# A change to a kernel

A Trainium2 kernel in Tile for eight cores. Each change is traced through the code before it is run; then its result is given, and at the end why.

## The inputs

From the reference program:

~~~python
kernel_name = 'mk_sandwich_d1_jaxref_r8_29403e'
_drawn_inputs = setup_float32
def setup_float32(seed: int=0):
    np.random.seed(seed)
    _w = jnp.asarray
    def _L0_attn_setup():
        import jax, jax.numpy as jnp
        import numpy as np
        import math
        B, L, D, H = (32, 64, 512, 32)
        HD = D // H
        key = jax.random.key(0)
        ks = jax.random.split(key, 9)
        s = 1.0 / math.sqrt(D)
        return {'x': jax.random.normal(ks[0], (B, L, D), jnp.float32), 'Wq': jax.random.normal(ks[1], (D, D), jnp.float32) * s, 'bq': jax.random.normal(ks[2], (D,), jnp.float32) * s, 'Wk': jax.random.normal(ks[3], (D, D), jnp.float32) * s, 'bk': jax.random.normal(ks[4], (D,), jnp.float32) * s, 'Wv': jax.random.normal(ks[5], (D, D), jnp.float32) * s, 'bv': jax.random.normal(ks[6], (D,), jnp.float32) * s, 'Wo': jax.random.normal(ks[7], (D, D), jnp.float32) * s, 'bo': jax.random.normal(ks[8], (D,), jnp.float32) * s}
    _L0_attn_in = _L0_attn_setup()
    def _L0_ffn_setup():
        import jax, jax.numpy as jnp
        import numpy as np
        THRESH_FACTOR = 0.7
        def _bitlinear(x, w, scale):
            w_abs = jnp.abs(w)
            thr = jnp.mean(w_abs) * THRESH_FACTOR
            wq = jnp.sign(w) * (w_abs > thr).astype(w.dtype)
            w_scaled = wq * scale
            return jnp.einsum('bsd,od->bso', x, w_scaled)
        key = jax.random.key(0)
        k1, k2, k3, k4 = jax.random.split(key, 4)
        dim, hidden = (512, 2048)
        x = jax.random.normal(k1, (2, 256, dim), dtype=jnp.float32)
        gate_w = jax.random.normal(k2, (hidden, dim), dtype=jnp.float32) / np.sqrt(dim)
        up_w = jax.random.normal(k3, (hidden, dim), dtype=jnp.float32) / np.sqrt(dim)
        down_w = jax.random.normal(k4, (dim, hidden), dtype=jnp.float32) / np.sqrt(hidden)
        return {'x': x, 'gate_w': gate_w, 'gate_scale': jnp.ones((hidden, 1), jnp.float32), 'up_w': up_w, 'up_scale': jnp.ones((hidden, 1), jnp.float32), 'down_w': down_w, 'down_scale': jnp.ones((dim, 1), jnp.float32)}
    _L0_ffn_in = _L0_ffn_setup()
    _d = {'L0_attn_x': _L0_attn_in['x'], 'L0_attn_Wq': _L0_attn_in['Wq'], 'L0_attn_bq': _L0_attn_in['bq'], 'L0_attn_Wk': _L0_attn_in['Wk'], 'L0_attn_bk': _L0_attn_in['bk'], 'L0_attn_Wv': _L0_attn_in['Wv'], 'L0_attn_bv': _L0_attn_in['bv'], 'L0_attn_Wo': _L0_attn_in['Wo'], 'L0_attn_bo': _L0_attn_in['bo'], 'L0_ffn_gate_w': _L0_ffn_in['gate_w'], 'L0_ffn_gate_scale': _L0_ffn_in['gate_scale'], 'L0_ffn_up_w': _L0_ffn_in['up_w'], 'L0_ffn_up_scale': _L0_ffn_in['up_scale'], 'L0_ffn_down_w': _L0_ffn_in['down_w'], 'L0_ffn_down_scale': _L0_ffn_in['down_scale']}
    _x0 = _d['L0_attn_x']
    _d['L0_attn_x'] = jax.random.normal(jax.random.fold_in(jax.random.key(0), 1), (2, 512, 512), dtype=_x0.dtype)
    del _x0
    return _d
def setup_float32(seed=0):
    import zlib
    import numpy as np
    out = dict(_drawn_inputs(seed))
    spreads = {'L0_ffn_gate_scale': (1.0, 0.2),
     'L0_ffn_up_scale': (1.0, 0.2),
     'L0_ffn_down_scale': (1.0, 0.2)}
    factors = {}
    for name, (base, spread) in spreads.items():
        noise = np.random.default_rng([zlib.crc32(name.encode()), seed]).standard_normal(out[name].shape)
        drawn = base * np.exp(spread * noise) if base else spread * noise
        out[name] = jnp.asarray(drawn.astype(out[name].dtype))
    for name, factor in factors.items():
        out[name] = (out[name] * factor).astype(out[name].dtype)
    return out
def setup_inputs():
    return {k: jnp.asarray(v).astype(jnp.bfloat16) for k, v in setup_float32(0).items()}
~~~

## The kernel

This version passes the check below. Parts that the changes do not touch are left out, as marked.

~~~python
import concourse.bass as bass
from concourse import mybir
BF = mybir.dt.bfloat16
F32 = mybir.dt.float32
I32 = mybir.dt.int32
ET = mybir.EngineType
ALU = mybir.AluOpType
ACTF = mybir.ActivationFunctionType
AX = mybir.AxisListType
RG = [list(range(8))]
ALL = ("core_a", "core_b", "hbm")
HG = ("core_b", "hbm")
BIG = -1.0e30
SAFE = 75.0
def input_shard_spec():
    return {
        "L0_attn_x": (None, ALL, None),
        "L0_attn_Wq": (HG, None), "L0_attn_bq": (HG,),
        "L0_attn_Wk": (HG, None), "L0_attn_bk": (HG,),
        "L0_attn_Wv": (HG, None), "L0_attn_bv": (HG,),
        "L0_attn_Wo": (ALL, None),
        "L0_ffn_gate_w": (ALL, None),
        "L0_ffn_up_w": (ALL, None), "L0_ffn_up_scale": (ALL, None),
        "L0_ffn_down_w": (None, ALL),
    }
def kernel(tc, ins, outs):
    nc = tc.nc
    out = outs[0]
    V, A, T, G, S = nc.vector, nc.scalar, nc.tensor, nc.gpsimd, nc.sync
# ... lines 30 to 36 left out
    ):
        man = tc.manual_schedule(engines={ET.Pool, ET.SP, ET.PE, ET.Activation, ET.DVE})
        man.__enter__()
        x = sb.tile([128, 512], BF, name="x")
        S.dma_start(out=x[:], in_=ins["L0_attn_x"].rearrange("b t d -> (b t) d"))
        A.preload_act_table_set("natural_log_exp_and_others")
        wqkv = sb.tile([128, 3, 512], BF, name="wqkv")
        for i, n in enumerate(("Wk", "Wq", "Wv")):
            S.dma_start(out=wqkv[:, i, :], in_=ins["L0_attn_" + n][:, :])
        gw = sb.tile([128, 2, 512], BF, name="gw")
        S.dma_start(out=gw[:], in_=ins["L0_ffn_gate_w"].rearrange("(t p) d -> p t d", p=128))
        uw = sb.tile([128, 2, 512], BF, name="uw")
        S.dma_start(out=uw[:], in_=ins["L0_ffn_up_w"].rearrange("(t p) d -> p t d", p=128))
        dw = sb.tile([128, 4, 256], BF, name="dw")
        S.dma_start(out=dw[:], in_=ins["L0_ffn_down_w"].rearrange("(t p) d -> p t d", p=128))
        vecs = cp.tile([128, 1], BF, name="vecs")
        with nc.allow_non_contiguous_dma("small vector"):
            S.dma_start(out=vecs[:, 0:1], in_=ins["L0_attn_bq"].rearrange("(p o) -> p o", o=1))
        bvr = cp.tile([1, 128], BF, name="bvr")
        S.dma_start(out=bvr[:], in_=ins["L0_attn_bv"].rearrange("(o d) -> o d", o=1))
        wo = sb.tile([64, 512], BF, name="wo")
        S.dma_start(out=wo[:], in_=ins["L0_attn_Wo"][:, :])
        gsr = cp.tile([16, 128], BF, name="gsr")
        S.dma_start(out=gsr[:], in_=ins["L0_ffn_gate_scale"].rearrange("(r p) o -> r (p o)", p=128))
        usb = cp.tile([128, 2], BF, name="usb")
        with nc.allow_non_contiguous_dma("small vector"):
            S.dma_start(out=usb[:], in_=ins["L0_ffn_up_scale"].rearrange("(t p) o -> p (t o)", p=128))
        scd = cp.tile([128, 512], BF, name="scd")
        S.dma_start(out=scd[:], in_=ins["L0_ffn_down_scale"].rearrange("h o -> (o h)").partition_broadcast(128))
        bor = cp.tile([1, 512], BF, name="bor")
        S.dma_start(out=bor[:], in_=ins["L0_attn_bo"].rearrange("(o d) -> o d", o=1))
        xh = []
        for h in range(2):
            t = sb.tile([64, 512], BF, name="xh%d" % h)
            for b in range(2):
                S.dma_start(out=t[32 * b:32 * b + 32, :], in_=ins["L0_attn_x"][b, 32 * h:32 * h + 32, :])
            xh.append(t)
        idn = cp.tile([128, 128], BF, name="idn")
        G.memset(idn[:], 1.0)
        G.affine_select(out=idn[:], in_=idn[:], compare_op=ALU.is_equal, fill=0.0, base=0,
                        pattern=[[-1, 128]], channel_multiplier=1)
        maskq = cp.tile([128, 128], BF, name="maskq")
        G.memset(maskq[:], 0.0)
        G.affine_select(out=maskq[:], in_=maskq[:], compare_op=ALU.is_ge, fill=BIG, base=0,
                        pattern=[[-1, 128]], channel_multiplier=1)
        maskk = cp.tile([128, 128], BF, name="maskk")
        G.memset(maskk[:], 0.0)
        G.affine_select(out=maskk[:], in_=maskk[:], compare_op=ALU.is_ge, fill=BIG, base=0,
                        pattern=[[1, 128]], channel_multiplier=-1)
        epst = cp.tile([128, 1], F32, name="epst")
        V.memset(epst[:], 1e-5)
        nhalf = cp.tile([128, 1], F32, name="nhalf")
        V.memset(nhalf[:], -0.5)
        onesf = cp.tile([128, 128], F32, name="onesf")
        V.memset(onesf[:], 1.0 / (2048 * 512))
        ones = cp.tile([128, 128], BF, name="ones")
        V.memset(ones[:], 1.0)
        sl = sb.tile([128, 2, 2, 256], BF, name="sl")
        V.memset(sl[:], 0.0)
        dpat = cp.tile([128, 2, 32], BF, name="dpat")
# ... lines 97 to 99 left out
        vz = sb.tile([128, 4, 4, 2, 32], BF, name="vz")
        V.memset(vz[:], 0.0)
        xg = sb.tile([128, 4, 8, 64], BF, name="xg")
        ms_all = sb.tile([128, 8, 3], F32, name="ms_all")
        og = [sb.tile([128, 8, 32], BF, name="og%d" % h) for h in range(2)]
        wgu = [[sb.tile([128, 8, 4, 128], BF, name="wgu%d%d" % (t, g)) for g in range(2)] for t in range(2)]
        wdn = [sb.tile([128, 8, 512], BF, name="wdn%d" % t) for t in range(2)]
        wot = sb.tile([128, 8, 4, 64], BF, name="wot")
        fin = [sb.tile([128, 8, 256], BF, name="fin%d" % h) for h in range(2)]
# ... lines 109 to 112 left out
        sem = list(cc.sems)
        def gather(dst, src):
            n = dst
            nd = len(src.shape) - 1
            ax = " ".join("abc"[:nd])
            s = sem.pop()
            if nd > 1:
                dst = dst.rearrange("p r %s -> p r (%s)" % (ax, ax))
                src = src.rearrange("p %s -> p (%s)" % (ax, ax))
            cc.remote_dma_broadcast_einops(dst, src, remote_sem=s, repeat="R p f -> S p R f")
            cc.wait_inc(s, 16, acquire=[n])
        dm = cp.tile([128, 2, 8, 64], BF, name="dm")
# ... lines 125 to 129 left out
        def stats(src, nm):
            st = wk.tile([src.shape[0], 6], F32, name=nm + "st")
            V.bn_stats(out=st[:], in_=src)
            mv = wk.tile([src.shape[0], 2], F32, name=nm + "mv")
            V.bn_aggr(out=mv[:], in_=st[:])
            return mv
        mv = stats(x[:], "l1")
        pm = cp.tile([128, 2], F32, name="pm")
        V.reduce_sum(out=pm[:], in_=idn[:].rearrange("p (j a d) -> p a j d", j=4, a=2), axis=AX.XY)
        pmq = cp.tile([128, 2], F32, name="pmq")
        V.tensor_scalar(out=pmq[:], in0=pm[:], scalar1=0.25, scalar2=None, op0=ALU.mult)
        hself = cp.tile([128, 8], F32, name="hself")
        V.reduce_sum(out=hself[:], in_=idn[:].rearrange("p (h d) -> p h d", h=8), axis=AX.X)
        hsel = cp.tile([128, 8], BF, name="hsel")
        V.tensor_copy(out=hsel[:], in_=hself[:])
        lnv = wk.tile([128, 1], F32, name="lnv")
        A.activation(out=lnv[:], in_=mv[:, 1:2], func=ACTF.Ln, bias=epst[:])
        rs1 = wk.tile([128, 1], F32, name="rs1")
        A.activation(out=rs1[:], in_=lnv[:], func=ACTF.Exp, scale=-0.5)
        xn = sb.tile([128, 512], BF, name="xn")
        V.tensor_scalar(out=xn[:], in0=x[:], scalar1=mv[:, 0:1], scalar2=rs1[:], op0=ALU.subtract, op1=ALU.mult)
        wT = sb.tile([128, 3, 4, 128], BF, name="wT")
        def w_transpose(i, cpy):
            tq = ps_m.tile([128, 4, 128], BF, name="tq", tag="m")
            for k in range(4):
                T.transpose(tq[:, k, :], wqkv[:, i, 128 * k:128 * k + 128], idn[:])
            cpy(out=wT[:, i, :, :], in_=tq[:])
        def warm(n, w=512):
            wm = ps_m.tile([128, 512], F32, name="wm", tag="m")
            for _ in range(n):
                T.matmul(wm[:, 0:w], lhsT=idn[:], rhs=wT[:, 0].rearrange("p k c -> p (k c)")[:, 0:w],
                         start=True, stop=True)
        w_transpose(0, A.copy)
        xnt = sb.tile([128, 8, 4, 64], BF, name="xnt")
        tps = [ps_s.tile([128, 3 if i == 0 else 1, 128], BF, name="tp%d" % i, tag="s") for i in range(2)]
# ... lines 165 to 173 left out
        msum = sb.tile([128, 3], F32, name="msum")
        for i, w in enumerate((gw, uw)):
            junk = wk.tile([128, 1024], BF, name="junk")
            A.activation(out=junk[:], in_=w[:].rearrange("p a b -> p (a b)"), func=ACTF.Abs,
                         accum_out=msum[:, i:i + 1])
        V.tensor_reduce(out=msum[:, 2:3], in_=dw[:].rearrange("p a b -> p (a b)"), axis=AX.X, op=ALU.add,
                        apply_absolute_value=True)
# ... lines 181 to 183 left out
        raw = [sb.tile([128, 2, 4, 128], BF, name="raw%d" % t) for t in range(3)]
        def raw_gu(t, cpy):
            tr = ps_s.tile([128, 2, 4, 128], BF, name="tr", tag="s")
            for g, w in enumerate((gw, uw)):
                for k in range(4):
                    T.transpose(tr[:, g, k, :], w[:, t, 128 * k:128 * k + 128], idn[:])
            cpy(out=raw[t][:], in_=tr[:])
        raw_gu(0, V.tensor_copy)
        raw_gu(1, V.tensor_copy)
        wot_s = sb.tile([128, 4, 64], BF, name="wot_s")
        tw = ps_m.tile([128, 4, 64], BF, name="tw", tag="m")
        for k in range(4):
            T.transpose(tw[:, k, :], wo[:, 128 * k:128 * k + 128], idn[0:64, 0:64])
        A.copy(out=wot_s[:], in_=tw[:])
        gather(wot[:], wot_s[:])
        bqf = cp.tile([128, 1], F32, name="bqf")
        V.tensor_copy(out=bqf[:], in_=vecs[:])
        usf = cp.tile([128, 2], F32, name="usf")
        V.tensor_copy(out=usf[:], in_=usb[:])
        pms = ps_s.tile([128, 24], F32, name="pms", tag="s")
        T.matmul(pms[:], lhsT=onesf[:], rhs=ms_all[:].rearrange("p r c -> p (r c)"), start=True, stop=True)
        tg = ps_m.tile([128, 16], BF, name="tg", tag="m")
        T.transpose(tg[:], gsr[:], idn[0:16, 0:16])
        gsc = cp.tile([128, 16], F32, name="gsc")
        A.copy(out=gsc[:], in_=tg[:])
        mean = sb.tile([128, 3], F32, name="mean")
        V.reduce_sum(out=mean[:], in_=pms[:].rearrange("p (r c) -> p c r", r=8), axis=AX.X)
        thr = sb.tile([128, 2, 3], F32, name="thr")
# ... lines 212 to 214 left out
        def ternary_ops(t, i):
            dst = sb.tile([128, 512], BF, name="tern%d%d" % (t, i))
            src = (raw[t][:, i] if i < 2 else raw[2][:, t]).rearrange("p k c -> p (k c)")
            gt = sb.tile([128, 512], BF, name="gt%d%d" % (t, i))
            lt = sb.tile([128, 512], BF, name="lt%d%d" % (t, i))
            hi, lo = thr[:, 0, i:i + 1], thr[:, 1, i:i + 1]
            if i < 2:
                return dst, [
                    lambda: V.tensor_scalar(out=gt[:], in0=src, scalar1=hi, scalar2=None, op0=ALU.is_gt),
                    lambda: V.tensor_scalar(out=lt[:], in0=src, scalar1=lo, scalar2=None, op0=ALU.is_lt),
                    lambda: V.tensor_tensor(out=dst[:], in0=gt[:], in1=lt[:], op=ALU.subtract)]
            us = usf[:, t:t + 1]
            return dst, [
                lambda: V.tensor_scalar(out=gt[:], in0=src, scalar1=hi, scalar2=us, op0=ALU.is_gt, op1=ALU.mult),
                lambda: V.tensor_scalar(out=lt[:], in0=src, scalar1=lo, scalar2=us, op0=ALU.is_lt, op1=ALU.mult),
                lambda: V.tensor_tensor(out=gt[:], in0=gt[:], in1=lt[:], op=ALU.subtract),
                lambda: V.tensor_tensor(out=dst[:], in0=gt[:], in1=scd[:], op=ALU.mult)]
        w_c00, ops = ternary_ops(0, 0)
        for f in ops:
            f()
        qz = sb.tile([128, 2, 512], BF, name="qz")
        qT = sb.tile([128, 512], BF, name="qT")
        kT = sb.tile([128, 512], BF, name="kT")
        sq = sb.tile([128, 2, 512], BF, name="sq")
        pk = [ps_o.tile([128, 256], F32, name="pk%d" % i, tag="po%d" % i) for i in range(2)]
        pq = [ps_m.tile([128, 256], F32, name="pq%d" % i, tag="m") for i in range(2)]
# ... lines 241 to 244 left out
        A.copy(out=kT[:, 0:256], in_=pk[0][:])
        V.tensor_copy(out=kT[:, 256:512], in_=pk[1][:])
        V.tensor_tensor(out=sq[:, 1, :], in0=kT[:], in1=kT[:], op=ALU.mult)
# ... lines 248 to 251 left out
        A.activation(out=qT[:, 0:256], in_=pq[0][:], func=ACTF.Identity, bias=bqf[:])
        V.tensor_scalar(out=qT[:, 256:512], in0=pq[1][:], scalar1=bqf[:], scalar2=None, op0=ALU.add)
        A.activation(out=sq[:, 0, 0:256], in_=pq[0][:], func=ACTF.Square, bias=bqf[:])
        V.tensor_tensor(out=sq[:, 0, 256:512], in0=qT[:, 256:512], in1=qT[:, 256:512], op=ALU.mult)
        for a in range(2):
            V.tensor_scalar(out=qz[:, a, :], in0=qT[:], scalar1=pmq[:, a:a + 1], scalar2=None, op0=ALU.mult)
        pv = ps_s.tile([128, 4, 128], F32, name="pv", tag="s")
        def v_proj(ts):
            for t in ts:
                for k in range(4):
                    T.matmul(pv[:, t, :], lhsT=xg[:, k, 2 * t:2 * t + 2, :].rearrange("p r t -> p (r t)"),
                             rhs=wT[:, 2, k, :], start=(k == 0), stop=False)
                T.matmul(pv[:, t, :], lhsT=ones[0:1, :], rhs=bvr[:], start=False, stop=True)
        pn = ps_o.tile([128, 2, 4, 8], F32, name="pn", tag="po0")
        for t in range(4):
            T.matmul(pn[:, 1, t, :], lhsT=sq[:, 1, 128 * t:128 * t + 128], rhs=hsel[:], start=True, stop=True)
        v_proj((0,))
        for t in range(4):
            T.matmul(pn[:, 0, t, :], lhsT=sq[:, 0, 128 * t:128 * t + 128], rhs=hsel[:], start=True, stop=True)
        nmx = sb.tile([128, 2], BF, name="nmx")
        V.tensor_reduce(out=nmx[:], in_=pn[:].rearrange("p i t h -> p i (t h)"), axis=AX.X, op=ALU.max)
        pb = ps_o.tile([1, 2, 128], BF, name="pb", tag="po1")
        for i in range(2):
            T.transpose(pb[:, i, :], nmx[:, i:i + 1], idn[:])
        v_proj((1, 2, 3))
        for a in range(2):
            A.copy(out=vz[:, :, :, a, 16 * a:16 * a + 16],
                   in_=pv[:].rearrange("p t (j a d) -> p t j a d", j=4, a=2)[:, :, :, a, :])
        bmx = sb.tile([1, 2], F32, name="bmx")
        V.tensor_reduce(out=bmx[:], in_=pb[:], axis=AX.X, op=ALU.max)
        flag = sb.tile([1, 1], I32, name="flag")
        V.tensor_scalar(out=flag[:], in0=bmx[:, 0:1], scalar1=bmx[:, 1:2], scalar2=0.98 * 16.0 * SAFE * SAFE,
                        op0=ALU.mult, op1=ALU.is_gt)
        def segs(u):
            if u < 2:
                return [(u, 0, 0), (u, 1, 256)]
            return [(a, kb, 256 * a + 128 * (kb - 2)) for a in range(2) for kb in (2, 3)]
        po = [None, None]
        units = [(h, jp, u) for h in range(2) for jp in range(2) for u in range(3)]
        sps, pts = {}, {}
        def s_unit(i):
            h, jp, u = units[i]
            ps = ps_s.tile([128, 2, 512], F32, name="ps", tag="s")
            for (a, kb, o) in segs(u):
                n = 256 - 64 * kb
                for jj in range(2):
                    g = slice(32 * (2 * jp + jj), 32 * (2 * jp + jj) + 32)
                    T.matmul(ps[:, jj, o:o + n], lhsT=kT[g, 128 * kb:128 * kb + 128],
                             rhs=qz[g, a, 256 * h + 64 * kb:256 * h + 256], start=True, stop=True,
                             tile_position=(g.start, 0))
            sps[i] = ps
        s_unit(0)
        s_unit(1)
        trd = ps_m.tile([128, 2, 4, 128], BF, name="trd", tag="m")
        for t in range(2):
            for d in range(4):
                T.transpose(trd[:, t, d, :], dw[:, d, 128 * t:128 * t + 128], idn[:])
        warm(3)
        mvx, xc, vxe = [], [], []
        for h in range(2):
            st = wk.tile([64, 6], F32, name="xst")
            V.bn_stats(out=st[:], in_=xh[h][:])
            mv = sb.tile([64, 2], F32, name="mvx%d" % h)
            V.bn_aggr(out=mv[:], in_=st[:])
            c = sb.tile([64, 512], F32, name="xc%d" % h)
            V.tensor_scalar(out=c[:], in0=xh[h][:], scalar1=mv[:, 0:1], scalar2=None, op0=ALU.subtract)
            v = sb.tile([64, 1], F32, name="vxe%d" % h)
            V.tensor_scalar(out=v[:], in0=mv[:, 1:2], scalar1=1e-5, scalar2=None, op0=ALU.add)
            mvx.append(mv)
            xc.append(c)
            vxe.append(v)
        pair = cp.tile([128, 128], F32, name="pair")
        for i in range(2):
            V.tensor_tensor(out=pair[:, 64 * i:64 * i + 64], in0=idn[:, 0:64], in1=idn[:, 64:128], op=ALU.add)
        V.tensor_scalar(out=pair[:], in0=pair[:], scalar1=0.5, scalar2=None, op0=ALU.mult)
        epsr = cp.tile([1, 2], F32, name="epsr")
        V.memset(epsr[:, 0:1], 0.0)
        V.memset(epsr[:, 1:2], 1e-5)
        oner = cp.tile([1, 128], F32, name="oner")
        V.memset(oner[:], 1.0)
        fv = nc.values_load(flag[0:1, 0:1], engines=[ET.PE, ET.Activation, ET.DVE], min_val=0, max_val=1,
                            skip_runtime_bounds_check_because="flag is 0 or 1 by construction")
        slow_sem = tc.alloc_semaphore("slow")
        with tc.If(fv > 0):
            slow_attention(nc, tc, slow_sem, sb, ps_o, ps_m, (sps[0], sps[1]), idn, qz, kT, vz, dpat, sl, maskq, maskk)
        def e_unit(i):
            h, jp, u = units[i]
            ps = sps.pop(i)
            pt = wk.tile([128, 2, 512], BF, name="pt", bufs=4)
            if u < 2:
                A.activation(out=pt[:, :, 0:448], in_=ps[:, :, 0:448], func=ACTF.Exp)
                blk = pt[:].rearrange("p j (g c) -> p (j g) c", c=256)[:, :, 0:64]
            else:
                A.activation(out=pt[:].rearrange("p j (g c) -> p j g c", c=256)[:, :, :, 0:192],
                             in_=ps[:].rearrange("p j (g c) -> p j g c", c=256)[:, :, :, 0:192], func=ACTF.Exp)
                blk = pt[:].rearrange("p j (g c) -> p (j g) c", c=128)[:, :, 0:64]
            V.tensor_tensor(out=blk, in0=blk, in1=dm[:, h, 0:blk.shape[1], :], op=ALU.mult)
            pts[i] = pt
        def pv_unit(i):
            h, jp, u = units[i]
            pt = pts.pop(i)
            if jp == 0 and u == 0:
                po[h] = ps_o.tile([128, 2, 256], F32, name="po%d" % h)
                T.matmul(po[h][:].rearrange("p a q -> p (a q)"), lhsT=idn[:],
                         rhs=sl[:, h].rearrange("p a q -> p (a q)"), start=True, stop=False, skip_group_check=True)
            for (a, kb, o) in segs(u):
                n = 256 - 64 * kb
                for jj in range(2):
                    last = (u == 2 and a == 1 and kb == 3)
                    c0 = 64 * jp + 32 * jj
                    c1 = 64 * (1 - jp) + 32 * jj
                    T.matmul(po[h][c0:c0 + 32, 0, 64 * kb:256], lhsT=vz[:, kb, 2 * jp + jj, a, :],
                             rhs=pt[:, jj, o:o + n], start=False, stop=last, tile_position=(0, c0),
                             skip_group_check=True)
                    T.matmul(po[h][c1:c1 + 32, 1, 64 * kb:256], lhsT=dpat[:, a, :],
                             rhs=pt[:, jj, o:o + n], start=False, stop=last, tile_position=(0, c1),
                             skip_group_check=True)
        def normalise(h):
            lnd = wk.tile([128, 256], F32, name="lnd")
            A.activation(out=lnd[:], in_=po[h][:, 1, :], func=ACTF.Ln)
            rec = wk.tile([128, 256], F32, name="rec")
            A.activation(out=rec[:], in_=lnd[:], func=ACTF.Exp, scale=-1.0)
            ot = sb.tile([128, 256], BF, name="ot%d" % h)
            for i in range(2):
                r0, r1 = 64 * i, 64 * (1 - i)
                V.tensor_tensor(out=ot[r0:r0 + 64, :], in0=po[h][r0:r0 + 64, 0, :], in1=rec[r1:r1 + 64, :],
                                op=ALU.mult)
            s = sem.pop()
            cc.remote_dma_broadcast_einops(og[h][:], ot[:].rearrange("p (s t) -> p s t", s=8), remote_sem=s,
                                           rearrange="R p S f -> S p R f")
            cc.wait_inc(s, 16, acquire=[og[h][:]])
        def rstd(mv, nm):
            ve = wk.tile([64, 1], F32, name=nm + "ve")
            V.tensor_scalar(out=ve[:], in0=mv[:, 1:2], scalar1=1e-5, scalar2=None, op0=ALU.add)
            rs = wk.tile([64, 1], F32, name=nm + "rs")
            G.tensor_tensor(out=rs[:], in0=ve[:], in1=nhalf[0:64, :], op=ALU.pow)
            return rs
        def proj_mm(h, pp=None, ks=(0, 1, 2, 3)):
            if pp is None:
                pp = ps_m.tile([64, 512], F32, name="pp", tag="m")
                for b in range(2):
                    T.matmul(pp[32 * b:32 * b + 32, :], lhsT=ones[0:1, 0:32], rhs=bor[:], start=True, stop=False,
                             tile_position=(0, 32 * b), skip_group_check=True)
            for k in ks:
                for b in range(2):
                    T.matmul(pp[32 * b:32 * b + 32, :], lhsT=og[h][:, 4 * b + k, :], rhs=wot[:, :, k, :],
                             start=False, stop=(k == 3), tile_position=(0, 32 * b), skip_group_check=True)
            return pp
        def ln2(h, pp):
            mv = stats(pp[:], "l2")
            rs2 = rstd(mv, "l2")
            junk = wk.tile([64, 512], BF, name="cvj")
            cv = wk.tile([64, 1], F32, name="cv")
            V.scalar_tensor_tensor(out=junk[:], in0=pp[:], scalar=2.0 / 512, in1=xc[h][:], op0=ALU.mult, op1=ALU.mult,
                                   accum_out=cv[:])
            return mv, rs2, cv
        def ln3(h, pp, mv, rs2, cv):
            va = wk.tile([64, 1], F32, name="va")
            V.scalar_tensor_tensor(out=va[:], in0=mv[:, 1:2], scalar=rs2[:], in1=cv[:], op0=ALU.mult, op1=ALU.add)
            V.scalar_tensor_tensor(out=va[:], in0=va[:], scalar=rs2[:], in1=vxe[h][:], op0=ALU.mult, op1=ALU.add)
            rs3 = wk.tile([64, 1], F32, name="rs3")
            G.tensor_tensor(out=rs3[:], in0=va[:], in1=nhalf[0:64, :], op=ALU.pow)
            n = wk.tile([64, 512], F32, name="n")
            V.tensor_scalar(out=n[:], in0=pp[:], scalar1=mv[:, 0:1], scalar2=rs2[:], op0=ALU.subtract, op1=ALU.mult)
            x1c = sb.tile([64, 512], F32, name="x1c%d" % h)
            V.tensor_tensor(out=x1c[:], in0=n[:], in1=xc[h][:], op=ALU.add)
            xn2 = sb.tile([64, 512], BF, name="xn2%d" % h)
            V.tensor_scalar(out=xn2[:], in0=x1c[:], scalar1=rs3[:], scalar2=None, op0=ALU.mult)
            return x1c, xn2
        def ln3_t(h, xn2):
            xT = sb.tile([128, 4, 64], BF, name="xT%d" % h)
            t2 = ps_m.tile([128, 4, 64], BF, name="t2", tag="m")
            for k in range(4):
                T.transpose(t2[:, k, :], xn2[:, 128 * k:128 * k + 128], idn[0:64, 0:64])
            V.tensor_copy(out=xT[:], in_=t2[:])
            return xT
        def x1_wide(h, x1c):
            x1w = sb.tile([128, 256], F32, name="x1w%d" % h)
            for i in range(2):
                A.activation(out=x1w[64 * i:64 * i + 64, :], in_=x1c[:, 256 * i:256 * i + 256], func=ACTF.Identity,
                             bias=mvx[h][:, 0:1])
            return x1w
        hid = [sb.tile([128, 16, 64], BF, name="hid%d" % h) for h in range(2)]
        SUB = ((0, 4), (4, 4), (8, 4), (12, 2), (14, 2))
        def up_mm(h, xT, u):
            m0, n = SUB[u]
            pg = ps_s.tile([128, 2, 512], F32, name="pg", tag="s")
            for g in range(2):
                for i in range(n):
                    t, r = (m0 + i) // 8, (m0 + i) % 8
                    for k in range(4):
                        T.matmul(pg[:, g, 64 * i:64 * i + 64], lhsT=wgu[t][g][:, r, k, :],
                                 rhs=xT[:, k, :], start=(k == 0), stop=(k == 3))
            return pg
        def up_act(h, pg, u):
            m0, n = SUB[u]
            sg = wk.tile([128, 256], F32, name="sg")
            for i in range(n):
                m = 2 * ((m0 + i) % 8) + (m0 + i) // 8
                A.activation(out=sg[:, 64 * i:64 * i + 64], in_=pg[:, 0, 64 * i:64 * i + 64], func=ACTF.Silu,
                             scale=gsc[:, m:m + 1])
            V.tensor_tensor(out=hid[h][:, m0:m0 + n, :].rearrange("p a b -> p (a b)"),
                            in0=pg[:, 1, 0:64 * n], in1=sg[:, 0:64 * n], op=ALU.mult)
        def down_mm(h):
            pd = ps_m.tile([128, 256], F32, name="pd", tag="m")
            for m in range(16):
                for d in range(2):
                    T.matmul(pd[64 * d:64 * d + 64, :], lhsT=hid[h][:, m, :],
                             rhs=wdn[m // 8][:, m % 8, 256 * d:256 * d + 256],
                             start=(m == 0), stop=(m == 15), tile_position=(0, 64 * d), skip_group_check=True)
            return pd
        def finish(h, pd, x1w):
            mv = stats(pd[:], "l4")
            pst = ps_o.tile([128, 2], F32, name="pst%d" % h, tag="po%d" % h)
            T.matmul(pst[:], lhsT=oner[:], rhs=epsr[:], start=True, stop=False)
            T.matmul(pst[:], lhsT=pair[:], rhs=mv[:], start=False, stop=True)
            mn = wk.tile([128, 2], F32, name="mn4")
            V.tensor_copy(out=mn[:], in_=pst[:])
            dl = wk.tile([128, 1], F32, name="dl")
            V.tensor_tensor(out=dl[:], in0=mv[:, 0:1], in1=mn[:, 0:1], op=ALU.subtract)
            V.scalar_tensor_tensor(out=dl[:], in0=dl[:], scalar=dl[:], in1=mn[:, 1:2], op0=ALU.mult, op1=ALU.add)
            rs = wk.tile([128, 1], F32, name="rs4")
            G.tensor_tensor(out=rs[:], in0=dl[:], in1=nhalf[:], op=ALU.pow)
            y = wk.tile([128, 256], F32, name="y")
            V.tensor_scalar(out=y[:], in0=pd[:], scalar1=mn[:, 0:1], scalar2=rs[:], op0=ALU.subtract, op1=ALU.mult)
            yo = sb.tile([128, 256], BF, name="yo%d" % h)
            V.tensor_tensor(out=yo[:], in0=y[:], in1=x1w[:], op=ALU.add)
            gather(fin[h][:], yo[:])
        gather(wgu[0][0][:].rearrange("p r k c -> p r (k c)"), w_c00[:])
        todo = []
        dst = {}
        for (t, i) in ((0, 1), (1, 0), (1, 1), (0, 2), (1, 2)):
            w, ops = ternary_ops(t, i)
# ... lines 485 to 487 left out
        for f in todo[0:3]:
            f()
        todo = todo[3:]
        gather(*dst[(0, 1)])
        for i in range(12):
            e_unit(i)
            if i == 0:
                warm(3)
# ... lines 496 to 504 left out
            if i in (1, 2):
                gather(*dst[(1, i - 1)])
            if i == 7:
                normalise(0)
                gather(*dst[(0, 2)])
                gather(*dst[(1, 2)])
            if i < 9:
                warm(1, 256)
            if i == 10:
                pp0 = proj_mm(0, None, (0, 1))
        pv_unit(11)
        proj_mm(0, pp0, (2, 3))
        mr0 = ln2(0, pp0)
        normalise(1)
        A.preload_act_table(ACTF.Silu)
        warm(6)
        x1c0, xn20 = ln3(0, pp0, *mr0)
        pp1 = proj_mm(1)
        xT0 = ln3_t(0, xn20)
        pg = up_mm(0, xT0, 0)
        mr1 = ln2(1, pp1)
        pgn = up_mm(0, xT0, 1)
        up_act(0, pg, 0)
        x1c1, xn21 = ln3(1, pp1, *mr1)
        for u in range(1, 5):
            pg, pgn = pgn, (up_mm(0, xT0, u + 1) if u < 4 else None)
            up_act(0, pg, u)
        x1w0 = x1_wide(0, x1c0)
        xT1 = ln3_t(1, xn21)
        pd0 = down_mm(0)
        x1w1 = x1_wide(1, x1c1)
        pg = up_mm(1, xT1, 0)
        for u in range(5):
# ... lines 538 to 540 left out
            if u == 0:
                finish(0, pd0, x1w0)
        finish(1, down_mm(1), x1w1)
# ... lines 544 to 551 left out
def slow_attention(nc, tc, sem, sb, ps_o, ps_m, ss, idn, qz, kT, vz, dpat, sl, maskq, maskk):
    V, A, T = nc.vector, nc.scalar, nc.tensor
    qn = sb.tile([128, 2, 512], BF, name="qn")
    kn = sb.tile([128, 2, 512], BF, name="kn")
    vd = sb.tile([128, 4, 4, 2, 64], BF, name="vd")
    e = sb.tile([128, 2], F32, name="e")
    ne = sb.tile([128, 2], F32, name="ne")
    mpad = sb.tile([128, 128], BF, name="mpad")
    spt = sb.tile([128, 2, 2, 512], BF, name="spt")
    rec = sb.tile([128, 512], F32, name="srec")
    tm = ps_m.tile([128, 128], BF, name="tm", tag="m")
    pb = [ps_o.tile([128, 512], F32, name="pslow%d" % jp, tag="po%d" % jp) for jp in range(2)]
    count = [0]
    def step(eng, *fs):
        if count[0]:
            eng.wait_ge(sem, count[0])
        for f in fs:
            last = f()
        last.then_inc(sem, 1)
        count[0] += 1
# ... lines 572 to 643 left out
~~~

## The check

Each version is built for the chip and then run in the instruction-level simulator with its race detector on. The run must end, and the outputs must be finite and agree with the reference within bounds. A version can fail by a data race, a semaphore race, a deadlock, NaN or inf, wrong values, a read of memory that it has not written, or a refusal by the build. The simulator fills memory that was never written with NaN and refuses most reads of bytes that still belong to an earlier tile. Tile gives a tile its slot at its first write; tiles of one tag take their slots in the order in which the code first writes them, while other ready work may be reordered; a deadlock over slots is found when the kernel is built.

## Change 1, to the kernel above

~~~diff
--- before.py
+++ after.py
@@ -67,9 +67,11 @@
         S.dma_start(out=bor[:], in_=ins["L0_attn_bo"].rearrange("(o d) -> o d", o=1))
         xh = []
         for h in range(2):
-            t = sb.tile([64, 512], BF, name="xh%d" % h)
+            t = sb.tile([128, 256], BF, name="xh%d" % h)
             for b in range(2):
-                S.dma_start(out=t[32 * b:32 * b + 32, :], in_=ins["L0_attn_x"][b, 32 * h:32 * h + 32, :])
+                for d in range(2):
+                    S.dma_start(out=t[64 * d + 32 * b:64 * d + 32 * b + 32, :],
+                                in_=ins["L0_attn_x"][b, 32 * h:32 * h + 32, 256 * d:256 * d + 256])
             xh.append(t)
         idn = cp.tile([128, 128], BF, name="idn")
         G.memset(idn[:], 1.0)
@@ -127,10 +129,24 @@
             G.affine_select(out=dm[:, h].rearrange("p g (r t) -> p g r t", r=2),
                             in_=dm[:, h].rearrange("p g (r t) -> p g r t", r=2), compare_op=ALU.is_ge, fill=0.0,
                             base=32 * h, pattern=[[0, 8], [64, 2], [1, 32]], channel_multiplier=-1)
+        pair = cp.tile([128, 128], F32, name="pair")
+        hdif = cp.tile([128, 128], F32, name="hdif")
+        for i in range(2):
+            g = slice(64 * i, 64 * i + 64)
+            G.tensor_tensor(out=pair[:, g], in0=idn[:, 0:64], in1=idn[:, 64:128], op=ALU.add)
+            G.tensor_tensor(out=hdif[:, g], in0=idn[:, 64 * i:64 * i + 64], in1=idn[:, 64 - 64 * i:128 - 64 * i],
+                            op=ALU.subtract)
+        for t in (pair, hdif):
+            G.tensor_scalar(out=t[:], in0=t[:], scalar1=0.5, scalar2=None, op0=ALU.mult)
+        epsr = cp.tile([1, 3], F32, name="epsr")
+        G.memset(epsr[:], 0.0)
+        G.memset(epsr[:, 1:2], 1e-5)
+        oner = cp.tile([1, 128], F32, name="oner")
+        G.memset(oner[:], 1.0)
         def stats(src, nm):
             st = wk.tile([src.shape[0], 6], F32, name=nm + "st")
             V.bn_stats(out=st[:], in_=src)
-            mv = wk.tile([src.shape[0], 2], F32, name=nm + "mv")
+            mv = sb.tile([src.shape[0], 2], F32, name=nm + "mv")
             V.bn_aggr(out=mv[:], in_=st[:])
             return mv
         mv = stats(x[:], "l1")
@@ -196,6 +212,18 @@
             T.transpose(tw[:, k, :], wo[:, 128 * k:128 * k + 128], idn[0:64, 0:64])
         A.copy(out=wot_s[:], in_=tw[:])
         gather(wot[:], wot_s[:])
+        mvx, xc = [], []
+        for h in range(2):
+            m = sb.tile([128, 2], F32, name="mvx%d" % h)
+            for b in range(2):
+                for d in range(2):
+                    r = 64 * d + 32 * b
+                    G.tensor_copy(out=m[r:r + 32, :], in_=mv[64 * b + 32 * h:64 * b + 32 * h + 32, :])
+            c = sb.tile([128, 256], F32, name="xc%d" % h)
+            G.tensor_scalar(out=c[:], in0=xh[h][:], scalar1=m[:, 0:1], scalar2=None, op0=ALU.subtract)
+            G.tensor_scalar(out=m[:, 1:2], in0=m[:, 1:2], scalar1=1e-5, scalar2=None, op0=ALU.add)
+            mvx.append(m)
+            xc.append(c)
         bqf = cp.tile([128, 1], F32, name="bqf")
         V.tensor_copy(out=bqf[:], in_=vecs[:])
         usf = cp.tile([128, 2], F32, name="usf")
@@ -262,21 +290,23 @@
                     T.matmul(pv[:, t, :], lhsT=xg[:, k, 2 * t:2 * t + 2, :].rearrange("p r t -> p (r t)"),
                              rhs=wT[:, 2, k, :], start=(k == 0), stop=False)
                 T.matmul(pv[:, t, :], lhsT=ones[0:1, :], rhs=bvr[:], start=False, stop=True)
+        v_proj(range(4))
         pn = ps_o.tile([128, 2, 4, 8], F32, name="pn", tag="po0")
         for t in range(4):
             T.matmul(pn[:, 1, t, :], lhsT=sq[:, 1, 128 * t:128 * t + 128], rhs=hsel[:], start=True, stop=True)
-        v_proj((0,))
         for t in range(4):
             T.matmul(pn[:, 0, t, :], lhsT=sq[:, 0, 128 * t:128 * t + 128], rhs=hsel[:], start=True, stop=True)
+        warm(3)
         nmx = sb.tile([128, 2], BF, name="nmx")
         V.tensor_reduce(out=nmx[:], in_=pn[:].rearrange("p i t h -> p i (t h)"), axis=AX.X, op=ALU.max)
         pb = ps_o.tile([1, 2, 128], BF, name="pb", tag="po1")
         for i in range(2):
             T.transpose(pb[:, i, :], nmx[:, i:i + 1], idn[:])
-        v_proj((1, 2, 3))
         for a in range(2):
             A.copy(out=vz[:, :, :, a, 16 * a:16 * a + 16],
                    in_=pv[:].rearrange("p t (j a d) -> p t j a d", j=4, a=2)[:, :, :, a, :])
+        w_c01, ops01 = ternary_ops(0, 1)
+        ops01[0]()
         bmx = sb.tile([1, 2], F32, name="bmx")
         V.tensor_reduce(out=bmx[:], in_=pb[:], axis=AX.X, op=ALU.max)
         flag = sb.tile([1, 1], I32, name="flag")
@@ -307,28 +337,6 @@
             for d in range(4):
                 T.transpose(trd[:, t, d, :], dw[:, d, 128 * t:128 * t + 128], idn[:])
         warm(3)
-        mvx, xc, vxe = [], [], []
-        for h in range(2):
-            st = wk.tile([64, 6], F32, name="xst")
-            V.bn_stats(out=st[:], in_=xh[h][:])
-            mv = sb.tile([64, 2], F32, name="mvx%d" % h)
-            V.bn_aggr(out=mv[:], in_=st[:])
-            c = sb.tile([64, 512], F32, name="xc%d" % h)
-            V.tensor_scalar(out=c[:], in0=xh[h][:], scalar1=mv[:, 0:1], scalar2=None, op0=ALU.subtract)
-            v = sb.tile([64, 1], F32, name="vxe%d" % h)
-            V.tensor_scalar(out=v[:], in0=mv[:, 1:2], scalar1=1e-5, scalar2=None, op0=ALU.add)
-            mvx.append(mv)
-            xc.append(c)
-            vxe.append(v)
-        pair = cp.tile([128, 128], F32, name="pair")
-        for i in range(2):
-            V.tensor_tensor(out=pair[:, 64 * i:64 * i + 64], in0=idn[:, 0:64], in1=idn[:, 64:128], op=ALU.add)
-        V.tensor_scalar(out=pair[:], in0=pair[:], scalar1=0.5, scalar2=None, op0=ALU.mult)
-        epsr = cp.tile([1, 2], F32, name="epsr")
-        V.memset(epsr[:, 0:1], 0.0)
-        V.memset(epsr[:, 1:2], 1e-5)
-        oner = cp.tile([1, 128], F32, name="oner")
-        V.memset(oner[:], 1.0)
         fv = nc.values_load(flag[0:1, 0:1], engines=[ET.PE, ET.Activation, ET.DVE], min_val=0, max_val=1,
                             skip_runtime_bounds_check_because="flag is 0 or 1 by construction")
         slow_sem = tc.alloc_semaphore("slow")
@@ -345,7 +353,7 @@
                 A.activation(out=pt[:].rearrange("p j (g c) -> p j g c", c=256)[:, :, :, 0:192],
                              in_=ps[:].rearrange("p j (g c) -> p j g c", c=256)[:, :, :, 0:192], func=ACTF.Exp)
                 blk = pt[:].rearrange("p j (g c) -> p (j g) c", c=128)[:, :, 0:64]
-            V.tensor_tensor(out=blk, in0=blk, in1=dm[:, h, 0:blk.shape[1], :], op=ALU.mult)
+            G.tensor_tensor(out=blk, in0=blk, in1=dm[:, h, 0:blk.shape[1], :], op=ALU.mult)
             pts[i] = pt
         def pv_unit(i):
             h, jp, u = units[i]
@@ -380,56 +388,71 @@
             cc.remote_dma_broadcast_einops(og[h][:], ot[:].rearrange("p (s t) -> p s t", s=8), remote_sem=s,
                                            rearrange="R p S f -> S p R f")
             cc.wait_inc(s, 16, acquire=[og[h][:]])
-        def rstd(mv, nm):
-            ve = wk.tile([64, 1], F32, name=nm + "ve")
-            V.tensor_scalar(out=ve[:], in0=mv[:, 1:2], scalar1=1e-5, scalar2=None, op0=ALU.add)
-            rs = wk.tile([64, 1], F32, name=nm + "rs")
-            G.tensor_tensor(out=rs[:], in0=ve[:], in1=nhalf[0:64, :], op=ALU.pow)
-            return rs
-        def proj_mm(h, pp=None, ks=(0, 1, 2, 3)):
-            if pp is None:
-                pp = ps_m.tile([64, 512], F32, name="pp", tag="m")
-                for b in range(2):
-                    T.matmul(pp[32 * b:32 * b + 32, :], lhsT=ones[0:1, 0:32], rhs=bor[:], start=True, stop=False,
-                             tile_position=(0, 32 * b), skip_group_check=True)
-            for k in ks:
-                for b in range(2):
-                    T.matmul(pp[32 * b:32 * b + 32, :], lhsT=og[h][:, 4 * b + k, :], rhs=wot[:, :, k, :],
-                             start=False, stop=(k == 3), tile_position=(0, 32 * b), skip_group_check=True)
+        def proj_mm(h):
+            pp = ps_o.tile([128, 512], F32, name="pp%d" % h, tag="po%d" % h)
+            for k in (-1, 0, 1, 2, 3):
+                for d in range(2):
+                    for b in range(2):
+                        r = 64 * d + 32 * b
+                        if k < 0:
+                            lhsT, rhs = ones[0:1, 0:32], bor[:, 256 * d:256 * d + 256]
+                        else:
+                            lhsT, rhs = og[h][:, 4 * b + k, :], wot[:, 4 * d:4 * d + 4, k, :]
+                        T.matmul(pp[r:r + 32, 0:256], lhsT=lhsT, rhs=rhs, start=(k < 0), stop=(k == 3),
+                                 tile_position=(0, r), skip_group_check=True)
             return pp
-        def ln2(h, pp):
-            mv = stats(pp[:], "l2")
-            rs2 = rstd(mv, "l2")
-            junk = wk.tile([64, 512], BF, name="cvj")
-            cv = wk.tile([64, 1], F32, name="cv")
-            V.scalar_tensor_tensor(out=junk[:], in0=pp[:], scalar=2.0 / 512, in1=xc[h][:], op0=ALU.mult, op1=ALU.mult,
-                                   accum_out=cv[:])
-            return mv, rs2, cv
-        def ln3(h, pp, mv, rs2, cv):
-            va = wk.tile([64, 1], F32, name="va")
-            V.scalar_tensor_tensor(out=va[:], in0=mv[:, 1:2], scalar=rs2[:], in1=cv[:], op0=ALU.mult, op1=ALU.add)
-            V.scalar_tensor_tensor(out=va[:], in0=va[:], scalar=rs2[:], in1=vxe[h][:], op0=ALU.mult, op1=ALU.add)
-            rs3 = wk.tile([64, 1], F32, name="rs3")
-            G.tensor_tensor(out=rs3[:], in0=va[:], in1=nhalf[0:64, :], op=ALU.pow)
-            n = wk.tile([64, 512], F32, name="n")
-            V.tensor_scalar(out=n[:], in0=pp[:], scalar1=mv[:, 0:1], scalar2=rs2[:], op0=ALU.subtract, op1=ALU.mult)
-            x1c = sb.tile([64, 512], F32, name="x1c%d" % h)
-            V.tensor_tensor(out=x1c[:], in0=n[:], in1=xc[h][:], op=ALU.add)
-            xn2 = sb.tile([64, 512], BF, name="xn2%d" % h)
-            V.tensor_scalar(out=xn2[:], in0=x1c[:], scalar1=rs3[:], scalar2=None, op0=ALU.mult)
-            return x1c, xn2
+        def moments(pp, nm, cov=None):
+            st = wk.tile([128, 6], F32, name=nm + "st")
+            V.bn_stats(out=st[:], in_=pp[:, 0:256])
+            mv = sb.tile([128, 3], F32, name=nm + "mv")
+            n = 2
+            if cov is not None:
+                n = 3
+                junk = wk.tile([128, 256], BF, name="cvj")
+                V.scalar_tensor_tensor(out=junk[:], in0=pp[:, 0:256], scalar=4.0 / 512, in1=cov, op0=ALU.mult,
+                                       op1=ALU.mult, accum_out=mv[:, 2:3])
+            V.bn_aggr(out=mv[:, 0:2], in_=st[:])
+            return mv, n
+        def combine(pp, mv, n, nm):
+            pst = pp[:, 256:260]
+            T.matmul(pst[:, 0:n], lhsT=oner[:], rhs=epsr[:, 0:n], start=True, stop=False, skip_group_check=True)
+            T.matmul(pst[:, 0:n], lhsT=pair[:], rhs=mv[:, 0:n], start=False, stop=True, skip_group_check=True)
+            T.matmul(pst[:, 3:4], lhsT=hdif[:], rhs=mv[:, 0:1], start=True, stop=True, skip_group_check=True)
+            mm = sb.tile([128, 4], F32, name=nm + "mm")
+            V.tensor_copy(out=mm[:], in_=pst)
+            ve = sb.tile([128, 1], F32, name=nm + "ve")
+            G.tensor_scalar(out=ve[:], in0=mm[:, 3:4], scalar1=mm[:, 3:4], scalar2=mm[:, 1:2], op0=ALU.mult,
+                            op1=ALU.add)
+            rs = sb.tile([128, 1], F32, name=nm + "rs")
+            G.tensor_tensor(out=rs[:], in0=ve[:], in1=nhalf[:], op=ALU.pow)
+            return mm, ve, rs
+        def ln23(h, pp, mm, ve, rs2):
+            t = sb.tile([128, 5], F32, name="l3t%d" % h)
+            G.tensor_scalar(out=t[:, 0:1], in0=ve[:], scalar1=1e-5, scalar2=rs2[:], op0=ALU.subtract, op1=ALU.mult)
+            G.tensor_scalar(out=t[:, 1:2], in0=t[:, 0:1], scalar1=mm[:, 2:3], scalar2=rs2[:], op0=ALU.add,
+                            op1=ALU.mult)
+            G.tensor_tensor(out=t[:, 2:3], in0=t[:, 1:2], in1=mvx[h][:, 1:2], op=ALU.add)
+            rs3 = sb.tile([128, 1], F32, name="rs3%d" % h)
+            G.tensor_tensor(out=rs3[:], in0=t[:, 2:3], in1=nhalf[:], op=ALU.pow)
+            V.tensor_tensor(out=t[:, 3:4], in0=mm[:, 0:1], in1=rs2[:], op=ALU.mult)
+            x1c = sb.tile([128, 256], F32, name="x1c%d" % h)
+            V.scalar_tensor_tensor(out=x1c[:], in0=pp[:, 0:256], scalar=rs2[:], in1=xc[h][:], op0=ALU.mult,
+                                   op1=ALU.add)
+            G.tensor_tensor(out=t[:, 4:5], in0=mvx[h][:, 0:1], in1=t[:, 3:4], op=ALU.subtract)
+            xn2 = sb.tile([128, 256], BF, name="xn2%d" % h)
+            V.tensor_scalar(out=xn2[:], in0=x1c[:], scalar1=t[:, 3:4], scalar2=rs3[:], op0=ALU.subtract, op1=ALU.mult)
+            return x1c, xn2, t[:, 4:5]
         def ln3_t(h, xn2):
             xT = sb.tile([128, 4, 64], BF, name="xT%d" % h)
-            t2 = ps_m.tile([128, 4, 64], BF, name="t2", tag="m")
-            for k in range(4):
-                T.transpose(t2[:, k, :], xn2[:, 128 * k:128 * k + 128], idn[0:64, 0:64])
-            V.tensor_copy(out=xT[:], in_=t2[:])
+            t2 = ps_m.tile([128, 2, 128], BF, name="t2", tag="m")
+            for k in range(2):
+                T.transpose(t2[:, k, :], xn2[:, 128 * k:128 * k + 128], idn[:])
+            V.tensor_copy(out=xT[:].rearrange("p (d k) t -> p d k t", d=2),
+                          in_=t2[:].rearrange("p k (d t) -> p d k t", d=2))
             return xT
-        def x1_wide(h, x1c):
+        def x1_wide(h, x1c, bias):
             x1w = sb.tile([128, 256], F32, name="x1w%d" % h)
-            for i in range(2):
-                A.activation(out=x1w[64 * i:64 * i + 64, :], in_=x1c[:, 256 * i:256 * i + 256], func=ACTF.Identity,
-                             bias=mvx[h][:, 0:1])
+            A.activation(out=x1w[:], in_=x1c[:], func=ACTF.Identity, bias=bias)
             return x1w
         hid = [sb.tile([128, 16, 64], BF, name="hid%d" % h) for h in range(2)]
         SUB = ((0, 4), (4, 4), (8, 4), (12, 2), (14, 2))
@@ -453,46 +476,36 @@
             V.tensor_tensor(out=hid[h][:, m0:m0 + n, :].rearrange("p a b -> p (a b)"),
                             in0=pg[:, 1, 0:64 * n], in1=sg[:, 0:64 * n], op=ALU.mult)
         def down_mm(h):
-            pd = ps_m.tile([128, 256], F32, name="pd", tag="m")
+            pd = ps_m.tile([128, 512], F32, name="pd", tag="m")
             for m in range(16):
                 for d in range(2):
-                    T.matmul(pd[64 * d:64 * d + 64, :], lhsT=hid[h][:, m, :],
+                    T.matmul(pd[64 * d:64 * d + 64, 0:256], lhsT=hid[h][:, m, :],
                              rhs=wdn[m // 8][:, m % 8, 256 * d:256 * d + 256],
                              start=(m == 0), stop=(m == 15), tile_position=(0, 64 * d), skip_group_check=True)
             return pd
-        def finish(h, pd, x1w):
-            mv = stats(pd[:], "l4")
-            pst = ps_o.tile([128, 2], F32, name="pst%d" % h, tag="po%d" % h)
-            T.matmul(pst[:], lhsT=oner[:], rhs=epsr[:], start=True, stop=False)
-            T.matmul(pst[:], lhsT=pair[:], rhs=mv[:], start=False, stop=True)
-            mn = wk.tile([128, 2], F32, name="mn4")
-            V.tensor_copy(out=mn[:], in_=pst[:])
-            dl = wk.tile([128, 1], F32, name="dl")
-            V.tensor_tensor(out=dl[:], in0=mv[:, 0:1], in1=mn[:, 0:1], op=ALU.subtract)
-            V.scalar_tensor_tensor(out=dl[:], in0=dl[:], scalar=dl[:], in1=mn[:, 1:2], op0=ALU.mult, op1=ALU.add)
-            rs = wk.tile([128, 1], F32, name="rs4")
-            G.tensor_tensor(out=rs[:], in0=dl[:], in1=nhalf[:], op=ALU.pow)
+        def finish(h, pd, x1w, mv, n):
+            mm, ve, rs = combine(pd, mv, n, "l4%d" % h)
             y = wk.tile([128, 256], F32, name="y")
-            V.tensor_scalar(out=y[:], in0=pd[:], scalar1=mn[:, 0:1], scalar2=rs[:], op0=ALU.subtract, op1=ALU.mult)
+            V.tensor_scalar(out=y[:], in0=pd[:, 0:256], scalar1=mm[:, 0:1], scalar2=None, op0=ALU.subtract)
             yo = sb.tile([128, 256], BF, name="yo%d" % h)
-            V.tensor_tensor(out=yo[:], in0=y[:], in1=x1w[:], op=ALU.add)
+            V.scalar_tensor_tensor(out=yo[:], in0=y[:], scalar=rs[:], in1=x1w[:], op0=ALU.mult, op1=ALU.add)
             gather(fin[h][:], yo[:])
         gather(wgu[0][0][:].rearrange("p r k c -> p r (k c)"), w_c00[:])
         todo = []
         dst = {}
         for (t, i) in ((0, 1), (1, 0), (1, 1), (0, 2), (1, 2)):
-            w, ops = ternary_ops(t, i)
+            w, ops = ternary_ops(t, i) if (t, i) != (0, 1) else (w_c01, ops01[1:])
             out_ = (wgu[t][i][:].rearrange("p r k c -> p r (k c)") if i < 2 else wdn[t][:])
             dst[(t, i)] = (out_, w[:])
             todo += ops
-        for f in todo[0:3]:
+        for f in todo[0:2]:
             f()
-        todo = todo[3:]
+        todo = todo[2:]
         gather(*dst[(0, 1)])
         for i in range(12):
             e_unit(i)
             if i == 0:
-                warm(3)
+                warm(2)
             if i + 2 < 12:
                 s_unit(i + 2)
             if i >= 1:
@@ -502,45 +515,52 @@
             for f in todo[0:2]:
                 f()
             todo = todo[2:]
-            if i in (1, 2):
-                gather(*dst[(1, i - 1)])
+            if i == 1:
+                gather(*dst[(1, 0)])
             if i == 7:
                 normalise(0)
+                gather(*dst[(1, 1)])
                 gather(*dst[(0, 2)])
-                gather(*dst[(1, 2)])
             if i < 9:
                 warm(1, 256)
             if i == 10:
-                pp0 = proj_mm(0, None, (0, 1))
+                pp0 = proj_mm(0)
+                m0 = moments(pp0, "l20", xc[0][:])
+        c0 = combine(pp0, *m0, "l20")
         pv_unit(11)
-        proj_mm(0, pp0, (2, 3))
-        mr0 = ln2(0, pp0)
+        x1c0, xn20, b0 = ln23(0, pp0, *c0)
         normalise(1)
+        gather(*dst[(1, 2)])
         A.preload_act_table(ACTF.Silu)
-        warm(6)
-        x1c0, xn20 = ln3(0, pp0, *mr0)
-        pp1 = proj_mm(1)
+        warm(3)
         xT0 = ln3_t(0, xn20)
         pg = up_mm(0, xT0, 0)
-        mr1 = ln2(1, pp1)
         pgn = up_mm(0, xT0, 1)
         up_act(0, pg, 0)
-        x1c1, xn21 = ln3(1, pp1, *mr1)
-        for u in range(1, 5):
+        pp1 = proj_mm(1)
+        m1 = moments(pp1, "l21", xc[1][:])
+        pg, pgn = pgn, up_mm(0, xT0, 2)
+        c1 = combine(pp1, *m1, "l21")
+        up_act(0, pg, 1)
+        x1c1, xn21, b1 = ln23(1, pp1, *c1)
+        for u in range(2, 5):
             pg, pgn = pgn, (up_mm(0, xT0, u + 1) if u < 4 else None)
             up_act(0, pg, u)
-        x1w0 = x1_wide(0, x1c0)
-        xT1 = ln3_t(1, xn21)
+            if u == 3:
+                xT1 = ln3_t(1, xn21)
+        pg = up_mm(1, xT1, 0)
         pd0 = down_mm(0)
-        x1w1 = x1_wide(1, x1c1)
-        pg = up_mm(1, xT1, 0)
+        x1w0 = x1_wide(0, x1c0, b0)
+        x1w1 = x1_wide(1, x1c1, b1)
+        md0 = moments(pd0, "l40")
         for u in range(5):
             pgn = up_mm(1, xT1, u + 1) if u < 4 else None
             up_act(1, pg, u)
             pg = pgn
-            if u == 0:
-                finish(0, pd0, x1w0)
-        finish(1, down_mm(1), x1w1)
+            if u == 1:
+                finish(0, pd0, x1w0, *md0)
+        pd1 = down_mm(1)
+        finish(1, pd1, x1w1, *moments(pd1, "l41"))
         cc_ctx.__exit__(None, None, None)
         for h in range(2):
             for d in range(2):
~~~

### Trace

1. Inventory, in diff order.
 - `xh%d` becomes [128,256] BF, filled by four 32-row DMAs each.
 - `pair`, a new `hdif`, `epsr` (now [1,3]) and `oner` move to GpSimd, early.
 - The `mv` of `stats` moves to pool `sb`.
 - `mvx` and `xc` are built on GpSimd from the first LayerNorm's `mv`; `vxe` goes away.
 - `v_proj(range(4))` moves ahead of `pn`; `warm(3)` is added (tag "m"); `w_c01` and `ops01[0]()` come early.
 - The `e_unit` multiply moves to GpSimd.
 - `rstd`, `ln2` and `ln3` become `moments`, `combine` and `ln23`. `pp` is a full bank on tags po0/po1, and `pst` is columns 256:260 of the data bank.
 - `ln3_t` does two 128-wide transposes, and `x1_wide` is one activation.
 - `pd` is [128,512] on tag "m", and `finish` uses `combine`.
 - Gathers, warm-ups and main-sequence calls are reordered.

2. `xh` layout. For h=0, b=1, d=1, rows 96:128 take x[1, 0:32, 256:512]; for b=0, d=0, rows 0:32. The four DMAs cover all 128 rows and all 256 columns. The statistics copy puts `mv[64 * b + 32 * h : ... + 32]` into rows r = 64d+32b. For h=1, b=1 that is mv rows 96:128, the rows of x for b=1, t=32..63. Does `mv` still name the first statistics? Printed helpers assign it only locally, and the main-level loop that rebound it is removed. The match holds, and no PSUM operand reaches GpSimd here.

3. Constants. `pair` column c has 0.5 at rows c mod 64 and c mod 64 + 64. `hdif` for i=0 is idn[:,0:64] minus idn[:,64:128]; for i=1 it is idn[:,64:128] minus idn[:,0:64]; both are halved. So the `pair` product averages the two halves, and the `hdif` product is plus or minus half their mean difference. `epsr` is 0, 1e-5, 0 and fully written. The inputs come from `idn`, written earlier on GpSimd, and `oner` is fully set. The names exist before their first readers.

4. Does the moved V projection break PSUM order? `pv` is allocated before the call as before, and its bank holds four column groups done one after another: each group's five matmuls finish before the next group's start clears the bits. `pn` sits on another tag. `warm(3)` needs an "m" slot; the readers of `pq[0]` and `pq[1]` (the qT and sq writes) are issued earlier on their queues and need nothing from the warm-up. That leaves no cycle. `ops01[0]` reads `raw[0]` and `thr`, both written above it.

5. `e_unit` on GpSimd: `blk` is [128,4,64] for u=0 and u=1, and [128,8,64] for u=2 (two j times four groups of 128 columns). `pt` and `dm` are SBUF, so the Trainium skill's statement that GpSimd has no PSUM access is respected. For u=2, the columns that `blk` names are 0:64 and 128:192 of each 256 group, inside the exponentiated 0:192.

6. `proj_mm` on tag po0 at i=10. The previous holder `po[0]` was last read in `normalise(0)` at i=7. `pp1` comes after `normalise(1)`. The bank carries four 32-row groups, one for each of r=0,32,64,96, all on columns 0:256. Each group's start clears only its own quadrant, so the starts at k=-1 do not disturb each other. For d=1, k=3 the rhs is wot[:,4:8,3,:], 256 columns. Shapes agree.

7. `combine` for the projection: `moments` gets `cov`, so n=3. mv[:,2:3] comes from `accum_out`, mv[:,0:2] from `bn_aggr`. The three matmuls write columns 256:259 (start), 256:259 (accumulate) and 259:260 (start). Does the start clear lose the projection? By the Trainium skill's PSUM page only bits are cleared, not data, and the projection groups are complete, so 0:256 keep their values. The copy `V.tensor_copy(out=mm[:], in_=pst)` reads 256:260, and all four columns were written. Good for n=3.

8. Algebra of `ln23`. t0 = var·rs2, t1 = (t0 + cov)·rs2, and t2 adds var(x)+eps. cov: 4/512 times a half sum, averaged by 0.5 over two halves, gives 2/512 of the full sum, as before. x1c = pp·rs2 + xc, with t3 = mean·rs2 subtracted in xn2 and folded into the bias mvx - t3. The values match the old formula. In `ln3_t`, k=0 transposes columns 0:128 of both halves; output columns d·64+t map to chunk 2d+k, which is the written order "(d k)".

9. `combine` for the last LayerNorm. Calls: `md0 = moments(pd0, "l40")` and `moments(pd1, "l41")`. `cov=None`, so `n = 2`. `pd` comes from `ps_m.tile([128, 512], F32, name="pd", tag="m")`, and `down_mm` writes columns 0:256 of it. Then:
 - `T.matmul(pst[:, 0:n], ... start=True ...)` writes columns 256 and 257.
 - the `pair` matmul writes 256 and 257 again.
 - the `hdif` matmul on `pst[:, 3:4]` writes 259.
 Who writes column 258? Nothing in `down_mm`, `moments` or `combine` does. Yet `mm` is [128,4] and `V.tensor_copy(out=mm[:], in_=pst)` reads all of 256:260, column 258 included, on 128 partitions.

10. Could something save that read? A start clears bits and writes no data in unaddressed columns. The slot was used by earlier "m" tiles, the full-bank `wm` of `warm` among them, so the four bytes per partition at column 258 belong to an earlier tile or were never written. `finish` uses only `mm` columns 0, 1 and 3 (`mm[:,3:4]`, `mm[:,1:2]`, `mm[:,0:1]`), so on silicon the stray value would be harmless; but the check objects to the read itself. The path is unconditional: `finish(0, ...)` runs at u=1 on every core.

11. Remaining order. At i=10 PE issues `proj_mm(0)`, then after the loop `combine`, whose matmuls wait for VectorE's `moments`; VectorE needs nothing from `pv_unit(11)` for it. `pd0` keeps one "m" slot until `finish(0)`, with no other "m" tile between. `up_mm(1, xT1, 0)` before `down_mm(0)` takes an "s" slot freed by `up_act` calls already issued. The gathers of (1,0), (1,1), (0,2) and (1,2) each occur once, so the number of semaphore pops is unchanged. The `pp` and `pd` banks are shared by VectorE reads and PE writes within one tile, which tile-level dependencies order.

12. Weighing. Layout, algebra, slots and queue order hold in the printed lines; `slow_attention` is partly left out. The single certain fault is the four-column copy after only three columns are written, in both `finish` calls. It does not depend on schedule. The forecast is a refused read of unwritten or stale PSUM bytes at `finish(0)`.

Verdict before the run: it reads memory that it has not written, or goes out of bounds (chance of passing: 5 in 100).

### Result

The version read memory that it had not written, or went out of bounds.

~~~text
concourse.bass_interp.WorkerFailure: Worker process crashed during simulation: 2 (exit code 1), 3 (exit code 1), 4 (exit code 1), 5 (exit code 1), 6 (exit code 1), 8 (exit code 1)
Worker 2 raised RuntimeError: Attempt to read data for psum tensor pd_1523 (id: 59) accessed memory that's potentially conflicting with
- trd_432 (line 335, id: 21)
(The other workers' errors are in this exception's `raised`, and on stderr.)
~~~

## Trying a fix

Step 9 found this fault: `pd_1523` is the `pd` whose column 258 only `V.tensor_copy(out=mm[:], in_=pst)` reads. `trd_432` is the earlier full-bank tenant of tag "m". The opening matmul of `combine` must write three columns, since `epsr` holds a zero third.

~~~diff
--- before.py
+++ after.py
@@ -416,5 +416,5 @@
         def combine(pp, mv, n, nm):
             pst = pp[:, 256:260]
-            T.matmul(pst[:, 0:n], lhsT=oner[:], rhs=epsr[:, 0:n], start=True, stop=False, skip_group_check=True)
+            T.matmul(pst[:, 0:3], lhsT=oner[:], rhs=epsr[:], start=True, stop=False, skip_group_check=True)
             T.matmul(pst[:, 0:n], lhsT=pair[:], rhs=mv[:, 0:n], start=False, stop=True, skip_group_check=True)
             T.matmul(pst[:, 3:4], lhsT=hdif[:], rhs=mv[:, 0:1], start=True, stop=True, skip_group_check=True)
~~~

With n=2 the first matmul now writes 0, 1e-5 and 0 into columns 256:259, the `pair` product adds to the first two, and `hdif` writes column 259, so the copy reads four written columns. With n=3 nothing changes. No slot or semaphore count moves. The remaining risk is a race or a wrong value later in the run that the refused read hid; the printed order and algebra speak against one. Chance of passing: 82 in 100.

The patched version passed the check.

The pass confirms that column 258 was the gap: the copy no longer meets bytes of an earlier tile, and no second fault showed in the simulator; the patched version was not run on a chip. The patch cures the fault by giving the column a written zero. It adds no ordering and keeps every part of the change. Since `finish` never uses `mm[:, 2:3]`, the patch makes the read defined but changes no value that reaches an output. Narrowing the copy would be another place to mend.

## Why change 1 failed

The deciding rule comes from the check: most reads of bytes still held by an earlier tile are refused, this copy's among them, whether or not the value is used. Before the change `pst` was a tile of its own, [128, 2], and both columns were written before the copy read them. By the code, `finish` uses only columns 0, 1 and 3 of `mm`, so the stray value reaches no result; a chip was not run.

The trace in hindsight. Step 9 decided it, by asking who writes column 258 when n is 2. Step 10 left open whether the bytes were an earlier tile's or never written, and pointed to `wm` as one earlier holder; the message settles it as `trd`, another full-bank "m" tile. The message does not say which of the two `pd` tiles was read; `finish(0)` is likely, as it is issued first. The patched version's pass agrees with the closings of steps 2 to 8 and 11 in the simulator. Remarks on slots rest partly on left-out lines, since the pool sizes are not printed.

To carry over. When one helper serves calls with different column counts but copies a fixed-width PSUM slice, list the written columns for each count, and look for a gap between them.
